# A change to a kernel

A Trainium2 kernel in raw Bass. Each change is traced through the code before it is run; then its result is given, and at the end why.

## The inputs

From the reference program:

~~~python
kernel_name = 'mk_seq_postln_d2_jaxref_r8_61a16f'
~~~

The reference program's inputs, by name, type and shape:

~~~text
L0_attn_hidden_states: float32 [4, 1024, 128]
L0_attn_Wq: float32 [128, 128]
L0_attn_Wk: float32 [128, 128]
L0_attn_Wv: float32 [128, 128]
L0_attn_conv_q: float32 [128, 4]
L0_attn_conv_k: float32 [128, 4]
L0_attn_conv_v: float32 [128, 4]
L0_attn_Wb: float32 [4, 128]
L0_attn_Wmix: float32 [4, 128]
L0_attn_norm_w: float32 [32]
L0_attn_Wo: float32 [128, 128]
L0_ffn_router_w: float32 [8, 128]
L0_ffn_w1: float32 [8, 256, 128]
L0_ffn_w2: float32 [8, 128, 256]
L1_attn_a_param: float32 [128]
L1_attn_w_in: float32 [8, 16, 16]
L1_attn_w_a: float32 [8, 16, 16]
L1_ffn_w1_w: float32 [512, 128]
L1_ffn_w1_s: float32 [512]
L1_ffn_w2_w: float32 [512, 128]
L1_ffn_w2_s: float32 [512]
L1_ffn_h1_w: float32 [512, 512]
L1_ffn_h1_s: float32 [512]
L1_ffn_h2_w: float32 [512, 512]
L1_ffn_h2_s: float32 [512]
L1_ffn_w3_w: float32 [128, 512]
L1_ffn_w3_s: float32 [128]
~~~

## The kernel

This version passes the check below. Parts that the changes do not touch are left out, as marked.

~~~python
from contextlib import ExitStack
import numpy as np
import concourse.bass as bass
import concourse.mybir as mybir
from concourse.alu_op_type import AluOpType as ALU
F32 = mybir.dt.float32
F32R = mybir.dt.float32r
U32 = mybir.dt.uint32
ACT = mybir.ActivationFunctionType
AX = mybir.AxisListType
B, L, D = 4, 1024, 128
NH, DK, C = 4, 32, 32
TOK = 128
NT = L // TOK
W = B * TOK
# ... lines 16 to 39 left out
def build(nc, io):
    ctx = ExitStack()
    with ctx:
# ... lines 43 to 86 left out
        m1, m2, m3, m4 = (sb(n, [128, W]) for n in ("m1", "m2", "m3", "m4"))
# ... lines 88 to 155 left out
        names = """w_in cst_in conv_in x_in pk_half pk_stored pk_loaded tb_in fw_in ws_in0 ws_in1 ws_hi ws_lo xs_in tt_stored
# ... lines 157 to 163 left out
            r_done lg_ready tk1 tk2 tk3 tk4 tk5 th_done tk6 tk7 gate_ready gtp_done gt_hi gt_ready
            gbp_done gb_ready up_done gelu_done hi1 lo0 lo1 dn_done yg_ready acc_ready
            lru_proj lru_t lru_a lru_m lru_l lru_mult lru_gx lru_b lru_scan hst_ready x3_hi x3_ready
            g_done u_done g_act glu_f glu_hi fa_ready h1_done h1_act h1_hi fb_ready h2_done h2_act h2_hi f2_ready f2_last
            w3_done out_stored""".split()
        S = {n: sem(n) for n in names}
# ... lines 170 to 173 left out
        START = """m2_done wu_ready qp_step os_done s_ready o_copied x1 d2
            dn_done lo0 lo1 gelu_done yg_ready acc_ready gb_ready w3_done gt_ready rs3 d3 lg_ready mix_act
# ... lines 176 to 178 left out
        def after(name, n):
            return S[name], n + CREDIT.get(name, 0)
# ... lines 181 to 238 left out
        def _(sp):
# ... lines 240 to 322 left out
            def dense(m, a, f, inv=0):
                if isinstance(m, int) and m == 0:
# ... lines 325 to 330 left out
            def tails(f, m, a, l, inv=0):
                if a is not None and (not isinstance(a, int) or a < NT - 1):
                    if isinstance(a, int) and a == 3:
# ... lines 334 to 347 left out
        def _(pe):
# ... lines 349 to 421 left out
            def mean_product(n, t, src, bk):
                pe.wait_ge(S["y" + n], t + 1)
                mm(bank[bk][:, :], mean_w, src[:, :]).then_inc(S["mu" + n], 1)
            def var_product(n, t, src, bk):
                pe.wait_ge(S["sq" + n], t + 1)
                mm(bank[bk][:, :], mean_w, src[:, :]).then_inc(S["var" + n], 1)
            def delta_wu(t, n):
                pe.wait_ge(S["texp_ready"], CN * t + n + 1)
                pe.wait_ge(S["pk_loaded"], 16 * t)
                pe.wait_ge(*after("wu_ready", CN * t + n))
                for b in range(B):
                    i = mm(bank[0][:, b * 64:(b + 1) * 64], flat(texp[:, n % 2, b, :, :]),
                           flat(pk[:, b * CN + n, SKT:SVT + 1, :]))
                i.then_inc(S["m2_done"], 1)
# ... lines 436 to 462 left out
            def gate_rows(t, e):
                pe.wait_ge(*after("gt_ready", t + 1))
                pe.wait_ge(*after("gb_ready", E * t + e))
                mm(bank[7][:, :], sel[:, e:e + 1].broadcast_to([128, 128]), gtT[:, :]).then_inc(S["gbp_done"], 1)
# ... lines 467 to 480 left out
                    i = mm3(bank[6][:, :], wmh[:, o:o + 128], wml[:, o:o + 128], fbh[:, sh, :], fbl[:, sl, :],
                            start=c == 0, stop=c == HC - 1)
                i.then_inc(S["dn_done"], 1)
            def mix_gate(a):
                pe.wait_ge(S["x_in"], 16 * a + 16)
                mm(by_seq(bank[3][:, :]), wsm[:, 1, :], xv).then_inc(S["mixl_done"], 1)
            def head_sums(a):
                pe.wait_ge(S["osq_done"], a + 1)
                pe.wait_ge(*after("o_copied", CN * a + CN))
                mm(bank[2][:, :], head_w, a2[:, :]).then_inc(S["oss_done"], 1)
            def attention_out(a):
                pe.wait_ge(S["og_done"], a + 1)
                mm(by_seq(bank[3][:, :]), centre_w[:, :], xv, stop=False)
                mm(bank[3][:, :], wsm[:, 2, :], a3[:, :], start=False).then_inc(S["wo_done"], 1)
            def attention_var(a):
                pe.wait_ge(S["ors_done"], 2 * a + 2)
                var_product("1", a, a2, 2)
            def lru_gates(m):
                pe.wait_ge(S["x2"], m + 1)
                mm(bank[0][:, :], wsm[:, 3, :], x2[:, :]).then_inc(S["lru_proj"], 1)
                mm(bank[1][:, :], wsm[:, 4, :], x2[:, :]).then_inc(S["lru_proj"], 1)
            def router(a):
                pe.wait_ge(S["x1_hi"], 2 * a + 1)
                for b in range(B):
                    i = mm(bank[2][:, b * E:(b + 1) * E], x1[:, b * TOK:(b + 1) * TOK], wr[:, :])
                i.then_inc(S["r_done"], 1)
            def gate_turn(a):
                pe.wait_ge(S["gate_ready"], a + 1)
                for b in range(B):
                    i = mm(bank[3][0:E, b * TOK:(b + 1) * TOK], gate[:, b, :], ident)
                i.then_inc(S["gtp_done"], 1)
            def ramp1(a, s):
                project(s, 0)
                beta(s)
                delta_wu(a, 0)
                project(s, 1)
                delta_attn(a, 0)
                delta_state(a, 0)
                delta_wu(a, 1)
                project(s, 2)
                delta_attn(a, 1)
                delta_state(a, 1)
                delta_wu(a, 2)
                squares(s)
                delta_attn(a, 2)
                delta_state(a, 2)
                delta_wu(a, 3)
                gram(s, 0)
                mix_gate(a)
                delta_attn(a, 3)
                delta_state(a, 3)
                gram(s, 1)
                project(s + 1, 0)
                beta(s + 1)
                project(s + 1, 1)
            def ramp2(a, s):
                pe.wait_ge(S["wo_cen"], 1)
                pe.wait_ge(S["cen_ready"], 1)
                head_sums(a)
                squares(s)
                project(s, 2)
                attention_out(a)
                attention_var(a)
                gram(s, 0)
                router(a)
                pe.wait_ge(S["ws_lo"], WM // PIECE)
                pe.wait_ge(S["rs_ln"], 2 * (s + 1))
                up(a, 0)
                gram(s, 1)
                gate_turn(a)
            def ramp3(m, a, s):
                project(s, 0)
                head_sums(a)
                var_product("2", m, m2, 1)
                project(s, 1)
                attention_out(a)
                lru_gates(m)
                squares(s)
                attention_var(a)
                project(s, 2)
# ... lines 561 to 583 stand in the diff
                for e in range(E):
                    if m is not None:
                        if not isinstance(m, int) or m > 1 or e:
                            up(m, e)
                        if isinstance(m, int) and m in (0, 1) and e == 0:
                            pe.wait_ge(S["gram_read"], 2 * (LEAD + 2 + m))
# ... lines 590 to 595 stand in the diff
                        mix_gate(a)
                    if m is not None and e:
                        if f is not None and e == 1:
                            pe.wait_ge(*after("d4", f + 1))
                        down(m, e - 1)
                    if a is not None and e % 2 and e < E - 1:
                        delta_wu(a, e // 2 + 1)
                    if f is not None and e == E - 1:
                        if a is not None:
                            pe.wait_ge(*after("mix_act", a + 1))
                        var_product("4", f, f2, 3)
                if m is not None:
                    down(m, E - 1)
            def output_product(f):
                for c in range(FC):
                    pe.wait_ge(S["f2_ready"], FC * f + c + 1)
                    w = O_W3 + c * 128
                    i = mm3(bank[6][:, :], wfh[:, w:w + 128], wfl[:, w:w + 128], fah[:, c, :], fal[:, c, :],
                            start=c == 0, stop=c == FC - 1)
                i.then_inc(S["w3_done"], 1)
            def glu(f, c):
                pe.wait_ge(*after("g_act", FC * f + max(c - 1, 0)))
                g, u = O_G + c * 128, O_U + c * 128
                mm3(bank[gate_bank(c)][:, :], wfh[:, g:g + 128], wfl[:, g:g + 128], x3h[:, :], x3l[:, :])\
                    .then_inc(S["g_done"], 1)
                pe.wait_ge(*after("glu_f", FC * f + max(c - 1, 0)))
                if c == 1:
                    pe.wait_ge(*after("d4", f if not isinstance(f, int) or f < NT - 1 else f - 1))
                    pe.wait_ge(*after("yg_ready", E * (f + 2 if not isinstance(f, int) or f < NT - 2 else NT)))
                mm3(bank[up_bank(c)][:, :], wfh[:, u:u + 128], wfl[:, u:u + 128], x3h[:, :], x3l[:, :])\
                    .then_inc(S["u_done"], 1)
            def hidden(f, o, base, xh, xl, ready, done, chunks=range(FC)):
                for c, p in [(c, p) for c in chunks for p in (o, o + 1)]:
                    if o == 0 and p == 0:
                        pe.wait_ge(*after(ready, FC * f + c + 1))
                    if base == O_H2 and c == 0:
                        pe.wait_ge(S["h1_act"], FC * f + p + 1)
                    w = base + c * FF + p * 128
                    i = mm3(bank[4 + p][:, :], wfh[:, w:w + 128], wfl[:, w:w + 128], xh[:, c, :], xl[:, c, :],
                            start=c == 0, stop=c == FC - 1)
                    if c == FC - 1:
                        i.then_inc(S[done], 1)
            def tails(f, m, a, l, inv=0):
                if f is not None:
                    last = f + 2 if m is not None else NT
                    if isinstance(f, int) and f == 0:
                        pe.wait_ge(S["ws_lo"], NPIECE)
                    pe.wait_ge(*after("x3_ready", f + 1))
                    pe.wait_ge(*after("gelu_done", 3 * E * last))
                    glu(f, 0)
                if f is not None:
                    pe.wait_ge(*after("gb_ready", E * last))
                    glu(f, 1)
                if a is not None:
                    head_sums(a)
                if f is not None:
                    glu(f, 2)
                if m is not None:
                    var_product("2", m, m2, 1)
                if f is not None:
                    glu(f, 3)
                    pe.wait_ge(*after("g_act", FC * f + FC - 1))
                    pe.wait_ge(*after("glu_f", FC * f + FC - 1))
                    hidden(f, 0, O_H1, fah, fal, "fa_ready", "h1_done")
                    pe.wait_ge(*after("glu_f", FC * f + FC))
                if a is not None:
                    if l is not None:
                        pe.wait_ge(*after("rs4", 2 * l + 1))
                    attention_out(a)
                if m is not None:
                    lru_gates(m)
                if f is not None:
                    hidden(f, 2, O_H1, fah, fal, "fa_ready", "h1_done", range(2))
                if a is not None:
                    attention_var(a)
                if f is not None:
                    hidden(f, 2, O_H1, fah, fal, "fa_ready", "h1_done", range(2, FC))
                if f is not None:
                    hidden(f, 0, O_H2, fbh, fbl, "fb_ready", "h2_done", range(2))
                if m is not None:
                    pe.wait_ge(S["lru_t"], 2 * m + 2)
                    mean_product("3", m, m1, 0)
# ... lines 678 to 681 left out
                if m is not None:
                    var_product("3", m, m2, 1)
# ... lines 684 to 687 left out
                leaving = isinstance(f, int) and f == NT - 2
                if f is not None and not leaving:
                    pe.wait_ge(S["h2_act"], FC * f + FC)
                if m is not None and not leaving:
                    pe.wait_ge(*after("d3", m + 1))
                    pe.wait_ge(*after("rs3", 2 * m + 1))
            def drain(l, f):
# ... lines 695 to 715 left out
                var_product("4", l, f2, 3)
# ... lines 717 to 740 left out
        def _(act):
# ... lines 742 to 801 left out
            def rstd_ln(n, t, bk, dst):
                act.wait_ge(S["var" + n], t + 1)
                A.activation(dst[:, :], bank[bk][:, :], ACT.Ln, bias=eps).then_inc(S["rs" + n], 1)
# ... lines 805 to 817 left out
            def head_exp(a):
                act.wait_ge(S["ors_done"], 2 * a + 1)
                A.activation(a5[:, :], a5[:, :], ACT.Exp, scale=-0.5).then_inc(S["ors_done"], 1)
            def attention_square(a):
                act.wait_ge(S["wo_done"], a + 1)
                A.activation(a2[:, :], bank[3][:, :], ACT.Square).then_inc(S["sq1"], 1)
            def lru_tanh(m):
                act.wait_ge(S["x2"], m + 1)
                act.wait_ge(S["lru_proj"], 2 * m + 1)
                A.activation(m1[:, :], bank[0][:, :], ACT.Tanh, scale=0.5).then_inc(S["lru_t"], 1)
                act.wait_ge(S["lru_proj"], 2 * m + 2)
                A.activation(m2[:, :], bank[1][:, :], ACT.Tanh, scale=0.5).then_inc(S["lru_t"], 1)
            def lru_decay(m):
                if isinstance(m, int) and m == 0:
                    act.wait_ge(S["sp_step"], SP_STEPS)
                act.wait_ge(S["lru_t"], 2 * m + 2)
                A.activation(m4[:, :], m2[:, :], ACT.Exp, scale=spv[:, 11:12], bias=spv[:, 11:12])\
                    .then_inc(S["lru_a"], 1)
                A.activation(m3[:, :], m2[:, :], ACT.Exp, scale=spv[:, 10:11], bias=spv[:, 10:11])\
                    .then_inc(S["lru_a"], 1)
            def lru_root(m):
                act.wait_ge(S["lru_m"], m + 1)
                A.activation(m4[:, :], m4[:, :], ACT.Ln, scale=-1.0).then_inc(S["lru_l"], 1)
                act.wait_ge(S["lru_l"], m + 1)
                A.activation(m4[:, :], m4[:, :], ACT.Exp, scale=0.5).then_inc(S["lru_mult"], 1)
            def gate_tanh(a):
                act.wait_ge(S["tk3"], a + 1)
                A.activation(gw[:, :, 0], gw[:, :, 1], ACT.Tanh, scale=0.5).then_inc(S["th_done"], 1)
            def ramp1(a, s):
                for c in range(3):
                    heads_in(s, c)
                beta_in(s)
                A.preload_act_table_set(LN_EXP)
                norms_ln(s)
                norms_exp(s)
                key_spread(s, 0)
                key_spread(s, 1)
                mix_tanh(a)
                heads_in(s + 1, 0)
                beta_in(s + 1)
            def ramp2(a, s):
                head_squares(a)
                heads_in(s, 1)
                A.preload_act_table_set(LN_EXP)
                head_ln(a)
                head_exp(a)
                norms_ln(s)
                norms_exp(s)
                attention_square(a)
                key_spread(s, 0)
                rstd_ln("1", a, 2, a4)
                rstd_exp("1", a, a4)
                A.preload_act_table_set(SILU)
                heads_in(s, 2)
                key_spread(s, 1)
                gate_tanh(a)
            def ramp3(m, a, s):
                head_squares(a)
                square("2", m, m1, m2)
                A.preload_act_table_set(LN_EXP)
                head_ln(a)
                head_exp(a)
                rstd_ln("2", m, 1, m3)
                rstd_exp("2", m, m3)
                A.preload_act_table_set(SILU)
                heads_in(s, 0)
                heads_in(s, 1)
                attention_square(a)
                lru_tanh(m)
                A.preload_act_table_set(LN_EXP)
                rstd_ln("1", a, 2, a4)
                rstd_exp("1", a, a4)
                lru_decay(m)
                lru_root(m)
                norms_ln(s)
                norms_exp(s)
                A.preload_act_table_set(SILU)
                heads_in(s, 2)
                beta_in(s)
                gate_tanh(a)
# ... lines 898 to 904 stand in the diff
                    if m is not None:
                        k = E * m + e
                        s = high_slot(e)
                        act.wait_ge(S["up_done"], HC * k + 1)
                        act.wait_ge(*after("lo0", k))
                        if e == 0 and f is not None:
                            act.wait_ge(S["f2_ready"], FC * f + 3)
                        A.activation(hf[:, 0, :], bank[4][:, :], ACT.Gelu).then_inc(S["gelu_done"], 1)
                        act.wait_ge(*after("dn_done", E * m + max(e - 1, 0)))
                        if e == 0 and isinstance(m, int) and m in (0, 1):
                            act.wait_ge(S["gram_done"], 2 * (LEAD + 2 + m))
                        if e == 1 and isinstance(m, int) and m in (0, 1):
                            act.wait_ge(S["pk_stored"], 16 * (LEAD + 1 + m))
                        A.activation(fbh[:, s, :], bank[4][:, :], ACT.Gelu).then_inc(S["gelu_done"], 1)
                        act.wait_ge(S["up_done"], HC * k + 2)
                        act.wait_ge(*after("lo1", k))
                        if e == 0 and f is not None:
                            act.wait_ge(S["f2_ready"], FC * f + 4)
                        A.activation(hf[:, 1, :], bank[5][:, :], ACT.Gelu).then_inc(S["gelu_done"], 1)
                        act.wait_ge(S["gbp_done"], k + 1)
                        act.wait_ge(*after("yg_ready", E * m + max(e - 1, 0)))
                        A.activation(gb[:, e % 2, :], bank[7][:, :], ACT.Copy).then_inc(S["gb_ready"], 1)
                    if a is not None and e == 5:
                        mix_tanh(a)
                    if f is not None and e == 3:
                        square("4", f, f1, f2)
                if f is not None:
                    A.preload_act_table_set(LN)
                    rstd_ln("4", f, 3, f3)
            def silu(f, c):
                act.wait_ge(S["g_done"], FC * f + c + 1)
                act.wait_ge(*after("glu_f", FC * f + max(c - 1, 0)))
                A.activation(gb[:, c % 2, :], bank[gate_bank(c)][:, :], ACT.Silu,
                             scale=vec[:, V_S1 + c:V_S1 + c + 1]).then_inc(S["g_act"], 1)
            def gelu(f, o, done, acted, v, free, n):
                act.wait_ge(S[done], FC * f + o + 1 + (1 if done in START else 0))
                act.wait_ge(*after(free, n))
                A.activation(hf[:, o % 2, :], bank[4 + o][:, :], ACT.Gelu, scale=vec[:, v + o:v + o + 1])\
                    .then_inc(S[acted], 1)
            def gelu1(f, o):
                if o < 2:
                    gelu(f, o, "h1_done", "h1_act", V_HS1, "fa_ready", FC * f + 3 + o)
                else:
                    gelu(f, o, "h1_done", "h1_act", V_HS1, "fb_ready", FC * f + o - 1)
            def gelu2(f, o):
                if o < 2:
                    gelu(f, o, "h2_done", "h2_act", V_HS2, "fb_ready", FC * f + 3 + o)
                else:
                    gelu(f, o, "h2_done", "h2_act", V_HS2, "f2_ready", FC * f + o - 1)
            def tails(f, m, a, l, inv=0):
                F_, M_, A_, L_ = f is not None, m is not None, a is not None, l is not None
                if F_:
                    A.preload_act_table_set(SILU)
                    act.wait_ge(*after("yg_ready", E * (f + 2 if M_ else NT) - 1))
                    silu(f, 0)
                if A_:
                    head_squares(a)
                if F_:
                    act.wait_ge(*after("yg_ready", E * (f + 2 if M_ else NT)))
                    silu(f, 1)
                if M_:
                    square("2", m, m1, m2)
                if F_:
                    silu(f, 2)
                    silu(f, 3)
                A.preload_act_table_set(LN_EXP)
                if A_:
                    head_ln(a)
                if M_:
                    rstd_ln("2", m, 1, m3)
                if A_:
                    head_exp(a)
                if M_:
                    rstd_exp("2", m, m3)
                if L_:
                    rstd_exp("4", l, f3)
                if F_:
                    gelu1(f, 0)
                    gelu1(f, 1)
                if M_:
# ... lines 985 to 992 left out
                if A_:
                    rstd_ln("1", a, 2, a4)
# ... lines 995 to 998 left out
                if M_:
                    square("3", m, m1, m2)
# ... lines 1001 to 1005 left out
                if M_:
                    A.preload_act_table_set(LN_EXP)
                    rstd_ln("3", m, 1, m3)
                    rstd_exp("3", m, m3)
# ... lines 1010 to 1012 left out
            def drain(l, f):
# ... lines 1014 to 1020 left out
                rstd_ln("4", l, 3, f3)
# ... lines 1022 to 1039 left out
        def _(pool):
# ... lines 1041 to 1070 left out
            def t_spread(a, n):
                if isinstance(a, int) and a == 0:
# ... lines 1073 to 1099 left out
            def dense(m, a, f, inv=0):
                for e in range(E):
# ... lines 1102 to 1119 left out
                    if isinstance(m, int) and m == 0 and e < E - 1:
# ... lines 1121 to 1127 left out
            def tails(f, m, a, l, inv=0):
# ... lines 1129 to 1137 left out
                if a is not None and (not isinstance(a, int) or a < NT - 1):
# ... lines 1139 to 1164 left out
        def _(dve):
# ... lines 1166 to 1187 left out
            def value_rows(t):
                pack = pks[t]
                dve.wait_ge(S["qkv_act"], 3 * t + 3)
                V.transpose(pack[:, :, SVT, :], pack[:, :, SV, :]).then_inc(S["vt_done"], 1)
# ... lines 1192 to 1283 left out
            for t in range(LEAD):
# ... lines 1285 to 1288 left out
                value_rows(t)
# ... lines 1290 to 1300 left out
            def centre(n, t, buf, bk):
                dve.wait_ge(S["mu" + n], t + 1)
                tt(buf[:, :], buf[:, :], bank[bk][:, :], ALU.subtract).then_inc(S["d" + n], 1)
# ... lines 1304 to 1306 left out
            def delta_spread(t, n):
                k = CN * t + n
                dve.wait_ge(*after("m2_done", k + 1))
                dve.wait_ge(*after("os_done", k))
                tt(spread[:, :, :, :], rep(bank[0][:, 0:256].rearrange("p (s o c) -> p s o c", s=8, o=1), 2, NH),
                   heads(8), ALU.mult).then_inc(S["wu_ready"], 1)
# ... lines 1313 to 1346 left out
            def lru_gx(m):
                dve.wait_ge(S["lru_t"], 2 * m + 1)
                stt(m1[:, :], m1[:, :], 1.0, x2[:, :], ALU.add, ALU.mult).then_inc(S["lru_gx"], 1)
# ... lines 1350 to 1355 left out
            def lru_scan(m):
                dve.wait_ge(S["lru_mult"], m + 1)
                dve.wait_ge(S["lru_gx"], m + 1)
                stt(m1[:, :], m1[:, :], 0.5, m4[:, :], ALU.mult, ALU.mult).then_inc(S["lru_b"], 1)
                dve.wait_ge(S["lru_b"], m + 1)
                dve.wait_ge(*after("hst_ready", m))
                for b in range(B):
                    c = slice(b * TOK, (b + 1) * TOK)
                    i = V.tensor_tensor_scan(m2[:, c], m3[:, c], m1[:, c], hst[:, b:b + 1], ALU.mult, ALU.add)
                i.then_inc(S["lru_scan"], 1)
                dve.wait_ge(S["lru_scan"], m + 1)
                V.tensor_copy(hst[:, :], m2[:, TOK - 1:W:TOK]).then_inc(S["hst_ready"], 1)
                tt(m1[:, :], m2[:, :], x2[:, :], ALU.add).then_inc(S["y3"], 1)
# ... lines 1369 to 1381 left out
            def top_two(a):
                dve.wait_ge(S["r_done"], a + 1)
                V.tensor_copy(lg[:, :, :], bank[2][:, 0:B * E].rearrange("p (b e) -> p b e", b=B))\
                    .then_inc(S["lg_ready"], 1)
                dve.wait_ge(*after("lg_ready", a + 1))
                V.memset(mf[:, :, :], 0.0)
                for b in range(B):
                    i = V.max(mx[:, b, :], lg[:, b, :])
                i.then_inc(S["tk1"], 1)
                dve.wait_ge(S["tk1"], a + 1)
                tt(gw[:, :, 1], mx[:, :, 0], mx[:, :, 1], ALU.subtract).then_inc(S["tk3"], 1)
                for b in range(B):
                    i = V.max_index(mi[:, b, :], mx[:, b, :], lg[:, b, :])
                i.then_inc(S["tk2"], 1)
                dve.wait_ge(S["tk2"], a + 1)
                V.tensor_copy(mf[:, :, :], mi[:, :, 0:2]).then_inc(S["tk4"], 1)
                dve.wait_ge(S["tk4"], a + 1)
                for s in range(2):
                    i = tt(gt2[:, :, s, :], rep(iota[:, :].rearrange("p (o e) -> p o e", o=1), 1, B),
                           rep(mf[:, :, s:s + 1], 2, E), ALU.is_equal)
                i.then_inc(S["tk5"], 1)
            def gate_weights(a):
                dve.wait_ge(S["th_done"], a + 1)
                ts(gw[:, :, 1], gw[:, :, 0], -0.5, 0.5, ALU.mult, ALU.add).then_inc(S["tk6"], 1)
                dve.wait_ge(S["tk6"], 2 * a + 1)
                ts(gw[:, :, 0], gw[:, :, 0], 0.5, 0.5, ALU.mult, ALU.add).then_inc(S["tk6"], 1)
                dve.wait_ge(S["tk6"], 2 * a + 2)
                dve.wait_ge(S["tk5"], a + 1)
                for s in range(2):
                    i = tt(gt2[:, :, s, :], gt2[:, :, s, :], rep(gw[:, :, s:s + 1], 2, E), ALU.mult)
                i.then_inc(S["tk7"], 1)
                dve.wait_ge(S["tk7"], a + 1)
                tt(gate[:, :, :], gt2[:, :, 0, :], gt2[:, :, 1, :], ALU.add).then_inc(S["gate_ready"], 1)
            def gate_rows(a):
                dve.wait_ge(S["gtp_done"], a + 1)
                V.tensor_copy(gtT[0:E, :], bank[3][0:E, :]).then_inc(S["gt_hi"], 1)
                dve.wait_ge(S["gt_hi"], a + 1)
                tt(gtT[32:32 + E, :], bank[3][0:E, :], f32(gtT[0:E, :]), ALU.subtract).then_inc(S["gt_ready"], 1)
            def ramp1(a, s):
                delta_spread(a, 0)
                split_pieces(PIECES[s])
                delta_qp(a, 0)
                delta_out(a, 0)
                delta_spread(a, 1)
                delta_qp(a, 1)
                split_x(s + 1)
                delta_out(a, 1)
                delta_spread(a, 2)
                delta_qp(a, 2)
                unit_rows(s)
                delta_out(a, 2)
                delta_spread(a, 3)
                value_rows(s)
                beta_rows(s)
                delta_qp(a, 3)
                gram_rows(s, 0)
                delta_out(a, 3)
                mix(a)
                mix_end(a)
                gram_rows(s, 1)
            def ramp2(a, s):
                solve_in(2)
                split_pieces(PIECES[s][:2])
                head_scale(a)
                unit_rows(s)
                beta_rows(s)
                solve_out(1)
                attention_norm(a)
                top_two(a)
                value_rows(s)
                gram_rows(s, 0)
                gate_weights(a)
                gate_rows(a)
                gram_rows(s, 1)
            def ramp3(m, a, s):
                softplus_log()
                head_scale(a)
                scale("2", m, m1, m3, x2).then_inc(S["x2"], 1)
                lru_gx(m)
                attention_sum(a)
# ... lines 1462 to 1469 stand in the diff
                    .then_inc(S["kexp_dve"], 1)
                gate_weights(a)
# ... lines 1472 to 1482 stand in the diff
                        split_x(NT - 1)
                    if isinstance(m, int) and m == 0 and e in (1, 2, 4, 6):
                        p = (1, 2, 4, 6).index(e)
                        split_pieces((PIECES[NT - 2][2:] + PIECES[NT - 1])[p:p + 1])
                    if inv == 1 and e == 2:
                        solve_out(2)
                        solve_in(3)
                    if m is not None:
                        k = E * m + e
                        sh, sl = high_slot(e), low_slot(e)
                        dve.wait_ge(*after("gelu_done", 3 * k + 2))
                        dve.wait_ge(*after("dn_done", E * m + max(e - 1, 0)))
                        if e == 0 and isinstance(m, int) and m in (0, 1):
                            dve.wait_ge(S["pk_half"], 16 * (m + 1))
                        tt(fbl[:, sl, :], hf[:, 0, :], f32(fbh[:, sh, :]), ALU.subtract).then_inc(S["lo0"], 1)
                        dve.wait_ge(*after("gelu_done", 3 * k + 3))
                        V.tensor_copy(fbh[:, sh + 1, :], hf[:, 1, :]).then_inc(S["hi1"], 1)
                    if m is not None and e == E - 1:
                        gated(m, e - 1)
                    if a is not None:
                        (delta_out if e % 2 else delta_qp)(a, e // 2)
                    if e == 0 and f is not None:
                        dve.wait_ge(*after("w3_done", f + 1))
                        dve.wait_ge(*after("out_stored", 16 * f))
                        tt(f1[:, :], bank[6][:, :], x3[:, :], ALU.add).then_inc(S["d4"], 1)
                    if e == 0:
                        x = m - 1 if m is not None else f + 1 if f is not None else NT
                        if not isinstance(x, int) or 0 <= x < NT:
                            if f is not None:
                                dve.wait_ge(*after("d4", f + 1))
                            scale("3", x, m1, m3, x3).then_inc(S["x3_hi"], 1)
                            dve.wait_ge(S["x3_hi"], 2 * x + 1)
                            V.tensor_copy(x3h[:, :], x3[:, :]).then_inc(S["x3_hi"], 1)
                            dve.wait_ge(S["x3_hi"], 2 * x + 2)
                            tt(x3l[:, :], x3[:, :], f32(x3h[:, :]), ALU.subtract).then_inc(S["x3_ready"], 1)
                    if m is not None and 0 < e < E - 1:
                        gated(m, e - 1)
                    if a is not None and e % 2 and e < E - 1:
                        delta_spread(a, e // 2 + 1)
                if a is not None:
                    mix(a)
                if m is not None:
                    gated(m, E - 1)
                if a is not None:
                    mix_end(a)
                if m is not None:
                    dve.wait_ge(*after("acc_ready", (E - 1) * (m + 1)))
                    dve.wait_ge(*after("yg_ready", E * (m + 1)))
                    tt(m1[:, :], acc[:, :], yg[:, (E - 1) % 2, :], ALU.add).then_inc(S["d2"], 1)
                if inv == 5:
                    solve_out(3)
            def tails(f, m, a, l, inv=0):
                F_, M_, A_, L_ = f is not None, m is not None, a is not None, l is not None
                def glu(c):
                    k = FC * f + c
                    dve.wait_ge(*after("g_act", k + 1))
                    dve.wait_ge(S["u_done"], k + 1)
                    if c == 0 and isinstance(f, int) and f == 0:
                        dve.wait_ge(S["tt_stored"], 48)
                    if c == 0:
                        dve.wait_ge(*after("lo1", E * (f + 2 if M_ else NT)))
                    dve.wait_ge(*after("fa_ready", FC * f + max(c - 1, 0)))
                    stt(hf[:, c % 2, :], bank[up_bank(c)][:, :], vec[:, V_S2 + c:V_S2 + c + 1],
                        gb[:, c % 2, :], ALU.mult, ALU.mult).then_inc(S["glu_f"], 1)
                    dve.wait_ge(*after("glu_f", k + 1))
                    V.tensor_copy(fah[:, c, :], hf[:, c % 2, :]).then_inc(S["glu_hi"], 1)
                def hi(o, acted, done, dst, used, n):
                    dve.wait_ge(S[acted], FC * f + o + 1)
                    dve.wait_ge(*after(used, n))
                    V.tensor_copy(dst[:, o, :], hf[:, o % 2, :]).then_inc(S[done], 1)
                def hi1(o):
                    if F_:
                        hi(o, "h1_act", "h1_hi", fbh, "h2_done", FC * f)
                def hi2(o):
                    if F_:
                        hi(o, "h2_act", "h2_hi", fah, "h1_done", FC * f + FC)
                if F_:
                    glu(0)
                    glu(1)
                    glu(2)
# ... lines 1563 to 1565 left out
                if M_:
                    scale("2", m, m1, m3, x2).then_inc(S["x2"], 1)
# ... lines 1568 to 1571 left out
                if M_:
                    lru_input(m)
                    lru_scan(m)
# ... lines 1575 to 1580 left out
                if M_:
                    centre("3", m, m1, 0)
# ... lines 1583 to 1587 left out
                if isinstance(m, int) and m == NT - 1:
                    scale("3", m, m1, m3, x1).then_inc(S["x3_hi"], 1)
# ... lines 1590 to 1593 left out
                if A_:
                    gate_weights(a)
                hi2(2)
                hi2(3)
                if A_:
                    gate_rows(a)
# ... lines 1600 to 1700 left out
~~~

## The check

Each version is built for the chip and then run in the instruction-level simulator with its race detector on. The run must end, and the outputs must be finite and agree with the reference within bounds. A version can fail by a data race, a semaphore race, a deadlock, NaN or inf, wrong values, a read of memory that it has not written, or a refusal by the build. The simulator fills memory that was never written with NaN and refuses most reads of bytes that still belong to an earlier tile.

## Change 1, to the kernel above

~~~diff
--- before.py
+++ after.py
@@ -561,23 +561,25 @@
                 router(a)
                 beta(s)
                 pe.wait_ge(S["lru_t"], 2 * m + 2)
-                mean_product("3", m, m1, 0)
+                delta_wu(a + 1, 0)
                 pe.wait_ge(S["ws_lo"], WM // PIECE)
                 pe.wait_ge(S["rs_ln"], 2 * (s + 1))
                 up(a, 0)
+                mean_product("3", m, m1, 3)
+                pe.wait_ge(*after("d3", m + 1))
                 gate_turn(a)
                 gram(s, 0)
                 gram(s, 1)
-                var_product("3", m, m2, 1)
-                pe.wait_ge(*after("d3", m + 1))
-                pe.wait_ge(*after("rs3", 2 * m + 1))
+                pe.wait_ge(*after("lg_ready", a + 1))
+                var_product("3", m, m2, 2)
             def dense(m, a, f, inv=0):
                 if a is not None:
                     pe.wait_ge(*after("lg_ready", a))
                     if isinstance(m, int) and m == 0:
                         pe.wait_ge(S["qkv_act"], 3 * (LEAD + 2))
                         pe.wait_ge(S["bt_ready"], LEAD + 2)
-                    delta_wu(a, 0)
+                    if not isinstance(m, int) or m != 1:
+                        delta_wu(a, 0)
                 if isinstance(m, int) and m in (0, 1):
                     pe.wait_ge(S["ws_lo"], WM // PIECE)
                     pe.wait_ge(S["rs_ln"], 2 * (LEAD + 2 + m))
@@ -590,6 +592,8 @@
                         gate_rows(m, e)
                     if e == 0 and f is not None:
                         output_product(f)
+                    if isinstance(m, int) and m == 1 and e == 0:
+                        pe.wait_ge(*after("rs3", 2 * m - 1))
                     if a is not None:
                         (delta_state if e % 2 else delta_attn)(a, e // 2)
                     if a is not None and e == 4:
@@ -898,7 +902,7 @@
                 A.preload_act_table_set(LN_EXP)
                 key_spread(s, 0)
                 square("3", m, m1, m2)
-                rstd_ln("3", m, 1, m3)
+                rstd_ln("3", m, 2, m3)
                 rstd_exp("3", m, m3)
             def dense(m, a, f, inv=0):
                 for e in range(E):
@@ -1462,8 +1466,9 @@
                 attention_high(a)
                 lru_m(m)
                 attention_low(a)
+                lru_scan(m)
                 top_two(a)
-                lru_scan(m)
+                gate_weights(a)
                 unit_rows(s)
                 dve.wait_ge(S["kq_done"], 2 * s + 2)
                 tt(kspread[slot(s)][1], rep(pks[s][:, 8:16, SK:SK + 1, :], 2, NH), heads(8), ALU.mult)\
@@ -1472,11 +1477,15 @@
                 gate_rows(a)
                 centre("3", m, m1, 0)
                 value_rows(s)
+                centre("3", m, m1, 3)
+                gate_rows(a)
+                value_rows(s)
                 beta_rows(s)
+                delta_spread(a + 1, 0)
                 gram_rows(s, 0)
                 gram_rows(s, 1)
             def dense(m, a, f, inv=0):
-                if a is not None:
+                if a is not None and (not isinstance(m, int) or m != 1):
                     delta_spread(a, 0)
                 for e in range(E):
                     if isinstance(m, int) and m == 0 and e == 3:
~~~

### Trace

1. The hunks, in order.
   - PE `ramp3`: `delta_wu(a + 1, 0)` (bank 0) replaces the early mean product. `mean_product("3", m, m1, 3)` now writes bank 3, after `up(a, 0)`. `after("d3", m + 1)` moves in front of `gate_turn(a)`. `var_product("3")` moves to bank 2 behind `lg_ready`.
   - PE `dense`: `delta_wu(a, 0)` is skipped for m == 1, and a wait on `rs3` at `2 * m - 1` is added at e == 0.
   - ACT: `rstd_ln("3", m, 2, m3)` reads bank 2.
   - DVE `ramp3`: `lru_scan(m)` goes before `top_two(a)`, and a `gate_weights(a)` is added after `top_two(a)`.
   - DVE `ramp3` tail: `centre("3", m, m1, 3)`, `gate_rows(a)`, `value_rows(s)` and `delta_spread(a + 1, 0)` are added.
   - DVE `dense`: `delta_spread(a, 0)` is skipped for m == 1.

2. The resulting DVE `ramp3` is written out first. Only lines marked minus vanish, and the line after `.then_inc(S["kexp_dve"], 1)` is an untouched `gate_weights(a)` between two hunks. The order is: `lru_scan(m)`, `top_two(a)`, `gate_weights(a)`, `unit_rows(s)`, the kspread product, `gate_weights(a)`, `gate_rows(a)`, `centre("3", m, m1, 0)`, `value_rows(s)`, `centre("3", m, m1, 3)`, `gate_rows(a)`, `value_rows(s)`, `beta_rows(s)`, `delta_spread(a + 1, 0)`, then the gram rows. Four calls run twice: the old lines remain beside the new ones.

3. Skipped pieces in `dense`. With m = 1, the wait `after("rs3", 2 * m - 1)` asks for the first real `rs3` increment, which is the Ln of `rstd_ln("3", 0, ...)`. That is the reader of bank 2. The `delta_wu` and `delta_spread` skipped there are for tile a of `dense`, which is a + 1 of `ramp3` if `ramp3` is m = 0. The call sites are left out, but the guards agree with that.

4. Bank 2 for the variance. `router(a)` wrote bank 2, and `top_two` copies it out with `lg_ready`. PE waits `after("lg_ready", a + 1)` before `var_product("3", m, m2, 2)`, and ACT waits `var3` in `rstd_ln`. The order is closed for the logits.

5. Bank 3 for the mean. `attention_out(a)` wrote bank 3 earlier. ACT reads it in `attention_square`, and DVE reads it in helpers that are left out. The product waits `S["y3"]`, which `lru_scan` raises at its end on DVE after `attention_low(a)`. Whether every bank 3 reader comes before that lies partly in omitted lines.

6. Does the first `gate_weights(a)` in its new place get its input? It waits `th_done` >= a + 1, raised by `gate_tanh(a)` at the end of ACT's `ramp3`. That needs `tk3` from `top_two(a)`, which precedes it on DVE. The ACT steps before it that are printed need `lru_m`, `lru_proj` and others, and none of these lies behind `gate_weights`. So the first call runs. With a = 1 and one earlier call in `ramp2` for a = 0, `tk6` goes from 2 to 4, `tk7` from 1 to 2 and `gate_ready` from 1 to 2.

7. The second call with the same a = 1, in numbers.
   - `dve.wait_ge(S["th_done"], a + 1)` is already met.
   - `ts(gw[:, :, 1], gw[:, :, 0], -0.5, 0.5, ...)` is issued and will raise `tk6` to 5.
   - `dve.wait_ge(S["tk6"], 2 * a + 1)` asks for 3, and the count is already 4, so it holds nothing.
   - `ts(gw[:, :, 0], gw[:, :, 0], 0.5, 0.5, ...)` is issued and will raise it to 6.
   - `dve.wait_ge(S["tk6"], 2 * a + 2)` asks for 4, already met. `tk5` >= 2 is met from `top_two`.
   - `tt(gt2[:, :, s, :], gt2[:, :, s, :], rep(gw[:, :, s:s + 1], 2, E), ALU.mult)` then reads `gw[:, :, 0]` and `gw[:, :, 1]`, which the two preceding instructions write.

8. Is that read ordered by the queue alone? The Trainium skill's VectorE page says the per-op DRAIN does not make a same-engine read after write safe, and reports stale reads of a preceding instruction's output without a semaphore. The kernel itself waits between such pairs, as `tk1`, `tk2`, `lru_b` and `lru_scan` do. In the second call the thresholds belong to the first call's increments, so the waits order nothing. The next pair has the same defect: `tk7` >= 2 is already met when `tt(gate[:, :, :], gt2[:, :, 0, :], gt2[:, :, 1, :], ALU.add)` reads the `gt2` just multiplied.

9. Is the second call reached? Between the calls stand `unit_rows(s)` and the wait on `kq_done` at `2 * s + 2`. Their producers are left out, but in the code before the change they also stood ahead of the only `gate_weights(a)`, hence ahead of `gate_turn(a)`, which waits `gate_ready`. PE's printed work before `gate_turn` has gained `delta_wu(a + 1, 0)` and the mean product, and its added wait on `d3`. ACT reached `gate_tanh(a)` in step 6, after its norms. No printed line makes the second call depend on the newly delayed PE work.

10. What comes after it on DVE? `gate_rows(a)` waits `gtp_done` >= a + 1, raised only by PE's `gate_turn(a)`. On PE the lines are `mean_product("3", m, m1, 3)`, `pe.wait_ge(*after("d3", m + 1))`, `gate_turn(a)`. The count `d3` for m comes from `centre("3", ...)`, which now stands on DVE behind that first `gate_rows(a)`. PE waits for `centre`, DVE waits for `gate_turn`, and neither can move. `d3` is in `START`, but `after` adds its credit, so the preset count does not release PE. This is a cycle on every schedule.

11. Would later duplicates matter? `centre("3", m, m1, 0)` would subtract bank 0, which now holds the `delta_wu(a + 1, 0)` product, and a second `centre` would subtract bank 3 from the same `m1`. That would give wrong values and extra `d3` counts, but it lies behind the cycle of step 10.

12. Ranking. Two faults hold on every schedule. The read of `gw` behind spent waits in the second `gate_weights(a)` is executed first, while DVE is still advancing. The cycle between `gate_rows(a)` and `centre` shows only once DVE arrives at the following call and all engines stall. With the race detector on, the unordered write and read of `gw` (then `gt2`) is expected to be reported first. A report of the hang is the close alternative, should the detector accept queue order within VectorE.

Verdict before the run: it fails with a data race (chance of passing: 2 in 100).

### Result

The version failed with a data race.

~~~text
RaceCondition: Single-core race (core 0)
READ(gw_62) without proper synchronization with prior op WRITE(gw_62) which is DVE instruction #340, but this READ is only synchronized with DVE instructions through #336.
Prior Instruction I-7123 : DVE TensorScalarPtr wait:S[tk6]>=3 out=[dt.float32@gw_62_set:[[8, 128], [2, 4]]] in=[dt.float32@gw_62_set:[[8, 128], [2, 4]], 0.5, 0.5] op0=AluOpType.mult reverse0=False op1=AluOpType.add reverse1=False apply_transpose=False is_tensor_scalar_addr=False is_scalar_tensor_tensor=False is_tensor_tensor_scan=False negate_second_output=False  update:S[tk6]++1
Current Instruction I-7126 : DVE TensorTensor wait:S[tk5]>=2 out=[dt.float32@gt2_63_set:[[64, 128], [16, 4], [1, 8]]] in=[dt.float32@gt2_63_set:[[64, 128], [16, 4], [1, 8]], dt.float32@gw_62_set:[[8, 128], [2, 4], [0, 8]]] op=AluOpType.mult 
~~~

## Trying a fix

Steps 7 and 8 found this: I-7126 reads `gw_62` while I-7123, DVE #340, is unordered; DVE is synchronized through #336. One `gate_weights(a)` per `a` is needed. The early call stays; the old one goes, with the duplicated `gate_rows`, `centre` and `value_rows` of steps 10 and 11.

~~~diff
--- before.py
+++ after.py
@@ -1474,8 +1474,4 @@
                 tt(kspread[slot(s)][1], rep(pks[s][:, 8:16, SK:SK + 1, :], 2, NH), heads(8), ALU.mult)\
                     .then_inc(S["kexp_dve"], 1)
-                gate_weights(a)
-                gate_rows(a)
-                centre("3", m, m1, 0)
-                value_rows(s)
                 centre("3", m, m1, 3)
                 gate_rows(a)
~~~

With one call, each `tk6` and `tk7` wait again counts its own producer. `centre` on bank 3 then releases `gate_turn(a)` before `gate_rows(a)` waits for it, so the hidden cycle goes too. The remaining risk is left out: the Pool order behind `texp_ready` for `delta_wu(a + 1, 0)`, and other users of banks 0, 2 and 3. The printed waits fit together, so a pass is likely. Chance of passing: 87 in 100.

The patched version passed the check.

The run confirms that one `gate_weights(a)` per `a` clears the race and that the bank 3 order completes; the patched version was not run on a chip. The patch cures the fault and gives up no part of the change. The duplicated `value_rows` is found in step 2, not in steps 10 and 11. No run tested any of the four deletions alone, and the forecast's remark on the Pool order was a guess at left-out lines.

## Why change 1 failed

The deciding rule is on the Trainium skill's VectorE page: the per-op DRAIN does not make a same-engine read after write safe, so a semaphore wait that covers the write, or an explicit drain, has to stand between the two. Before the change `gate_weights(a)` ran once per `a`, so each `tk6` and `tk7` threshold belonged to the write in front of it.

A chip could read `gw` stale here, and the doubled call would also scale `gt2` twice. The stall at the first `gate_rows(a)` would stop it as well.

The trace in hindsight. The forecast was right. Steps 7 and 8 decided it, and both hold. Two steps contain slips that do not change the verdict. Step 6 puts `gate_tanh(a)` at the end of ACT's `ramp3`, but `key_spread(s, 0)`, `square("3", m, m1, m2)` and the `rstd` pair follow it. Step 9 says that PE's work before `gate_turn` has gained the mean product, but `mean_product("3", m, m1, 0)` already stood ahead of it; only `delta_wu(a + 1, 0)` and the wait on `d3` are new there. The result settles the doubt in step 12 about which fault is reported first. It also confirms the conclusion of step 9, which rested on left-out producers, since the second call was reached. No run showed the cycle of step 10 or the wrong values of step 11. The patched version has neither: it has one `centre`, on bank 3, ahead of the only `gate_rows(a)`. Steps 3 and 5 lean partly on omitted lines.

To carry over. When a change moves calls that wait on absolute semaphore counts, check in the resulting text that the old calls are gone: a second call with the same index finds its waits already met and orders nothing.
